# A change to a kernel

A Trainium2 kernel in raw Bass. Each change is traced through the code before it is run; then its result is given, and at the end why.

## The kernel

This version passes the check below. Parts that the changes do not touch are left out, as marked.

~~~python
from collections import Counter
from contextlib import ExitStack
import concourse.bass as bass
from concourse import mybir
ALU = mybir.AluOpType
ACT = mybir.ActivationFunctionType
F32 = mybir.dt.float32
F16 = mybir.dt.float16
I32 = mybir.dt.int32
U32 = mybir.dt.uint32
AX_X = mybir.AxisListType.X
P = 128
SEQS, TOK, D = 16, 512, 256
TT = TOK // P
KT = D // P
HEADS, HD = 16, 16
ATT_SCALE = HD ** -0.5
E, TOPK, GROUPS, TOPG = 16, 4, 4, 2
# ... lines 19 to 29 left out
MARK = 1.0e38
PADS = 8 - TOPK
SMALL = 16 * 5
# ... lines 33 to 39 stand in the diff
RING_X = 4
RING_W = 8
RING_S = 3
RING_F = 1
LATE, FILL = 1.5, 1.2
RING_P = 3
RING_Y = 4
# ... lines 47 to 53 stand in the diff
    out, tile = [], 0
    for ffn in range(2):
# ... lines 56 to 78 stand in the diff
    TAKES = dict(turnA=2, proj=2, second=2, gproj=1, kv=1, z=1, apply=2, regroup=2, out=2, turnR=2, logits=1,
                 rank=1, turn_w=1, small=1, turn_tab=1)
    GIVES = dict(xta_lo=("turnA", ("xta_lo_done",) * 2, lambda k, b: 2 * k + b + 1),
                 gelu=("proj", ("gelu_done",) * 2, lambda k, b: 2 * k + b + 1),
                 add_bias=("second", ("kq_biased",) * 2, lambda k, b: 2 * k + b + 1),
                 gate_bias=("gproj", ("gate_biased",), lambda k, b: k + 1),
                 kv_mask=("kv", ("kv_masked",), lambda k, b: k + 1),
                 mix=("z", ("mix_step",), lambda k, b: MIX_STEPS * k + 1),
                 gate_out=("apply", ("og_done",) * 2, lambda k, b: TT * k + 2 * b + 2),
                 ot=("regroup", ("ot_done",) * 2, lambda k, b: 2 * k + b + 1),
                 residual=("out", ("x2_done",) * 2, lambda k, b: 2 * k + b + 1),
                 xtf_lo=("turnR", ("xtf_hi_done", "xtf_lo_done"), lambda k, b: k + 1),
                 sigmoid=("logits", ("scores_done",), lambda k, b: k + 1),
                 slots=("rank", ("route_step",), lambda k, b: ROUTE_STEPS * k + BASE_AT),
                 w_lo=("turn_w", ("w_lo_done",), lambda k, b: k + 1),
                 w_copy=("turn_w", ("w_copied",), lambda k, b: k + 1),
                 small_lo=("small", ("rt_lo_done",), lambda k, b: k + 1),
                 table=("turn_tab", ("tab_done",), lambda k, b: k + 1))
    def __init__(self, n_weights, n_ffn, n_split):
# ... lines 98 to 103 stand in the diff
        self.banks, self.y_free, self.h_freed_by = {}, {}, {}
        self.rooms = [(i, 0.0) for i in range(RING_X)]
# ... lines 106 to 116 stand in the diff
    def nth(self, name, key):
        return self.order[name, key]
    def walk(self, pieces):
        for name, key in self.steps:
# ... lines 121 to 123 left out
        return next(q for q, st in enumerate(self.stage) if r in st["routings"])
    def stage_of_tile(self, t):
        return next(q for q, st in enumerate(self.stage) if st["tile"] <= t < st["tile"] + st["tiles"])
    def piece(self, name, key, *before):
        p = name, key
        self.begin[p], self.missing[p] = 0.0, 0
        for b in before:
            if b in self.ended:
                self.begin[p] = max(self.begin[p], self.ended[b])
            else:
                self.missing[p] += 1
                self.followers.setdefault(b, []).append(p)
        if not self.missing[p]:
            self.open.append(p)
    def happened(self, p, at):
        self.ended[p] = at
# ... lines 140 to 144 left out
    def lay_out(self):
        piece = self.piece
# ... lines 147 to 161 left out
        for r in range(2 * SEQS):
            self.route_pieces(r)
        for q in range(2 * NC):
            last = self.stage[q]["routings"][-1]
# ... lines 166 to 172 stand in the diff
            self.attention_pieces(n)
            self.sum_pieces("C1", n, n)
            self.sum_pieces("C2", n, SEQS + n)
            piece("store", ("C2", n), ("combine", (SEQS + n, 1)))
        piece("gate", 0)
    def route_pieces(self, r):
        piece, was = self.piece, r > 0
# ... lines 180 to 199 left out
        piece("weights", r, ("slots", r))
        for t in range(TT):
            piece("scatter", (r, t), ("slots", r), *[("next", "scatter", (r, t - 1) if t else (r - 1, TT - 1))] * (was or t > 0))
# ... lines 203 to 209 stand in the diff
        for b in range(2):
            self.piece("combine", (c, b), ("gather", (c, 2 * b + 1)), *[("combine", (c, 0))] * b)
    def attention_pieces(self, n):
        piece, was = self.piece, n > 0
# ... lines 214 to 237 left out
        piece("gate_out", n, ("apply", n))
        piece("regroup", n, ("gate_out", n))
        piece("ot", n, ("regroup", n))
# ... lines 241 to 249 stand in the diff
        freed = self.h_freed_by.get(g - 3)
        piece("silu", g, ("gate", g), *[("h_lo", g - 2)] * (g > 1))
        piece("up", g, ("gate", g), *[("prod", g - 1)] * (g > 0))
# ... lines 253 to 258 left out
            return
        self.h_freed_by[g] = "down", (g, 1)
        for b in range(2):
# ... lines 262 to 268 stand in the diff
                self.evicts.append(("yev", t))
            else:
                piece("shared_sum", (i, b), ("down", (g, b)))
                self.evicts.append(("shared_sum", (i, b)))
    def unit_for(self, at):
# ... lines 274 to 286 stand in the diff
        if name == "gate" or name == "up":
            unit = self.unit_now[key] if name == "gate" else self.units[key]
            return LATE if unit[0] == "shared" else FILL
# ... lines 290 to 292 left out
    def could_begin(self, p):
        name, key = p
        at = max(self.free[self.engine[name]], self.begin[p])
# ... lines 296 to 311 left out
    def put_in_order(self):
        while self.open:
            best = None
            for p in self.open:
                at = self.could_begin(p)
                if at is not None and (best is None or (at, self.rank(p)) < best[:2]):
                    best = at, self.rank(p), p
            if best is None:
                assert self.open == [("gate", len(self.units))], self.open
                break
            at, _, p = best
# ... lines 323 to 336 stand in the diff
        if name in self.GIVES:
            taker, sems, count = self.GIVES[name]
            for b, (bank, _, _, _) in enumerate(self.banks[taker, key]):
                self.idle.append((bank, sems[b], count(k, b), landed))
        if name == "load":
            slot, _ = self.rooms.pop(0)
# ... lines 343 to 348 left out
        if name == "gather" and key[1] % 2 == 0:
            half, freed_by, _ = self.halves.pop(0)
            self.half_of[key[0], key[1] // 2] = half, self.half_count[half], freed_by
            self.half_count[half] += 1
        if name == "combine":
            self.halves.append((self.half_of[key][0], k, landed))
# ... lines 355 to 363 stand in the diff
        self.happened(p, landed)
# ... lines 365 to 371 stand in the diff
def macaron(nc, x, q_w1, q_b1, q_w2, q_b2, k_w1, k_b1, k_w2, k_b2, v_w, v_b, g_w, g_b, p_w, p_b,
            router_w, e_bias, gate_w, up_w, down_w, sh_gate_w, sh_up_w, sh_down_w, out):
    ctx = ExitStack()
    with ctx:
        def sb(name, shape, dt=F32):
            return ctx.enter_context(nc.sbuf_tensor(name, shape, dt))
# ... lines 378 to 381 left out
        groups = [("gu", E), ("gu", E + 1), ("dn", E)]
        groups += [g for e in range(0, E, 2) for g in (("gu", e), ("gu", e + 1), ("dn", e))]
        N_FFN = len(groups)
        groups += [("at", a) for a in (K1, Q1, V, G)]
        N_SPLIT = len(groups)
        groups += [("at2", a) for a in (K2, Q2)] + [("pw", 0)]
        NG = len(groups)
        plan = Plan(NG, N_FFN, N_SPLIT)
        nth, stage = plan.nth, plan.stage
# ... lines 391 to 410 left out
        row0_16 = sb("row0_16", [P, P], F16)
        blockmask = sb("blockmask", [P, P])
        before = sb("before", [P, GROUPS, GROUPS])
        after = sb("after", [P, GROUPS, GROUPS])
        upto = sb("upto", [P, E, E])
        numbers = sb("numbers", [P, 3 * E], I32)
        expert = sb("expert", [P, E])
        slot_steps = sb("slot_steps", [P, E])
        tile_no = sb("tile_no", [P, 1])
        tile_row = sb("tile_row", [P, 1])
        xb = sb("xb", [P, RING_X, TT, D])
        bn = sb("bn", [P, 2, TT, 6])
        mv = sb("mv", [P, 2, TT, 2])
# ... lines 424 to 434 left out
        scores = sb("scores", [P, TT, E])
# ... lines 436 to 441 left out
        second = sb("second", [P, TT * GROUPS])
# ... lines 443 to 451 left out
        base = sb("base", [P, E])
        slots = sb("slots", [P, TT, E])
        slot8 = sb("slot8", [P, TT, 8])
        picked = sb("picked", [P, TT, TOPK, E])
        weight = sb("weight", [P, TT, TOPK])
        wsum = sb("wsum", [P, TT])
        wrec = sb("wrec", [P, TT])
        idx = sb("idx", [P, SEQS, TT, TOPK], U32)
        comb = sb("comb", [P, SEQS, TT, TOPK])
        held = sb("held", [P, E])
        fills = picked[:].rearrange("p t k e -> p (t k) e")
        n_of = sb("n_of", [P, E])
        upto_n = sb("upto_n", [P, E])
        ended = sb("ended", [P, E])
        t_expert = sb("t_expert", [P, 1])
        t_skip = sb("t_skip", [P, 1])
        t_cols = sb("t_cols", [P, 2])
        tiles_max = max(st["tiles"] for st in stage)
        tab = sb("tab", [P, NC, 2, tiles_max], I32)
        ends = sb("ends", [P, len(stage), E], I32)
        xtp = sb("xtp", [P, RING_P, 2 * KT, TOK], F16)
        sp_g = sb("sp_g", [P, 2, TOK])
        h_hi = sb("h_hi", [P, 3, TOK], F16)
        h_lo = sb("h_lo", [P, 3, TOK], F16)
        ybuf = sb("ybuf", [P, RING_Y, 2, D])
        yg = sb("yg", [P, 2, 2, TOPK, D])
        act32 = sb("act32", [P, 3, KT, TOK])
        gate = sb("gate", [P, TT, D])
        kqx = sb("kqx", [P, 2, TT, D])
        soft = sb("soft", [P, 2, TT * D])
        kv = sb("kv", [P, 2, P])
# ... lines 483 to 485 left out
        ot = soft[:, 1].rearrange("p (j h q) -> p j h q", j=2, h=HEADS)
# ... lines 487 to 499 left out
        xd = [nc.dram_tensor(f"xd{i}", [n, ROW], F16) for i, n in enumerate(rows_of[:NC])]
        yd = [nc.dram_tensor(f"yd{i}", [n, D], U32) for i, n in enumerate(rows_of[:NC])]
        zeros = nc.dram_tensor("zeros", [SLOT, ROW], F16)
# ... lines 503 to 545 left out
        zeros_stored = sem("zeros_stored")
        spare_zeroed = [sem(f"spare_zeroed{i}") for i in range(NC)]
        tails_filled = sem("tails_filled")
        scattered = [sem(f"scattered{i}") for i in range(RING_S)]
        xp_loaded = [sem(f"xp_loaded{i}") for i in range(RING_P)]
        gate_done = sem("gate_done")
        up_done = sem("up_done")
# ... lines 553 to 558 left out
        y_stored = [sem(f"y_stored{i}") for i in range(RING_Y)]
# ... lines 560 to 600 left out
        for n, (kind, i) in enumerate(groups):
# ... lines 602 to 627 left out
        def side(taker, key, b=0):
            return side_ps[plan.banks[taker, key][b][0]]
        def side_is_free(pe, taker, key, b=0):
# ... lines 631 to 637 left out
        def rows(stay):
            return xb[:, stay[0]]
        def stay_loaded(engine, stay):
            engine.wait_ge(xb_loaded[stay[0]], 16 * (stay[1] + 1))
        def stay_stored(engine, stay):
            engine.wait_ge(xb_stored[stay[0]], 16 * (stay[1] + 1))
        def combined(engine, c):
# ... lines 645 to 660 stand in the diff
                    head = 8 * half + 4 * b
                    yield (side("regroup", n, b)[64 * half:64 * half + 64, :]
# ... lines 663 to 666 left out
        def _(sp):
            for i, b in enumerate((g_b, k_b2, q_b2)):
                sp.dma_start(row_bias[:, i, :], b.partition_broadcast(P)).then_inc(rows_loaded, 16)
            sp.dma_start(pb_row, p_b.rearrange("(o d) -> o d", o=1)).then_inc(rows_loaded, 16)
            def wload(n):
                if n >= RING_W:
                    sp.wait_ge(w_turned, n - RING_W + 1)
                kind, i = groups[n]
                for (a, b), src in weight_dmas(kind, i):
# ... lines 676 to 680 left out
                    sp.dma_start(dst, src).then_inc(w_loaded[n % RING_W], 16)
            def load(key):
                slot, before = stay = plan.stays[key]
                kind, n = key
                if before:
                    sp.wait_ge(xb_stored[slot], 16 * before)
# ... lines 687 to 692 left out
                sp.dma_start(rows(stay), src).then_inc(xb_loaded[slot], 16)
            def store(key):
                kind, n = key
                if kind == "R":
                    stay, dst = stay_of(n), rview[n]
                    sp.wait_ge(shared_done, nth("shared_sum", (n, 1)) + 1)
                else:
                    stay, dst = plan.stays[key], oview[n]
                    combined(sp, SEQS + n)
                sp.dma_start(dst, rows(stay)).then_inc(xb_stored[stay[0]], 16)
            def zero_rows(i):
# ... lines 704 to 746 stand in the diff
        @block.tensor
        def _(pe):
            def three(out_ap, pairs, more=False):
                n = len(pairs)
                for i, (a_hi, a_lo, b_hi, b_lo) in enumerate(pairs):
                    pe.matmul(out_ap, a_hi, b_hi, start=(i == 0), stop=False)
                    pe.matmul(out_ap, a_hi, b_lo, start=False, stop=False)
                    last = pe.matmul(out_ap, a_lo, b_hi, start=False, stop=(i == n - 1 and not more))
                return last
            def turn_w(n):
# ... lines 757 to 763 left out
                last.then_inc(w_turned, 1)
# ... lines 765 to 771 left out
            def turnR(r):
                pe.wait_ge(xs_hi_done, r + 1)
                pe.wait_ge(xs_lo_done, r + 1)
                for hl in range(2):
# ... lines 776 to 781 left out
                    last.then_inc(turnedR, 1)
            def logits(r):
# ... lines 784 to 792 left out
                last.then_inc(logits_done, 1)
            def rank(r):
# ... lines 795 to 798 left out
                for s in range(1, TT + 1):
                    last = pe.matmul(ps[:, s * E:(TT + 1) * E], ones16[:],
                                     mask[:, 0:TT + 1 - s].rearrange("p t e -> p (t e)"), start=False, stop=(s == TT))
                last.then_inc(rank_done, 1)
            def turn_tab(q):
                pe.wait_ge(table_step, TABLE_STEPS * (q + 1))
                side_is_free(pe, "turn_tab", q)
                ps = side("turn_tab", q)
                for c in range(2):
                    last = pe.transpose(ps[0:1, c * P:(c + 1) * P], t_cols[:, c:c + 1], ident[:])
# ... lines 809 to 823 stand in the diff
            def gate_or_up(g, m, ps):
                kind, i = plan.units[g][:2]
                if kind == "shared":
# ... lines 827 to 830 left out
                    if m:
                        find_next(g)
# ... lines 833 to 843 stand in the diff
                return last
            def gate_(g):
                kind, i = plan.units[g][:2]
# ... lines 847 to 849 left out
                    if i == 0:
                        pe.wait_ge(w_lo_done, 3)
# ... lines 852 to 858 stand in the diff
                    pe.wait_ge(silu_done, g + 1 - GATES)
                gate_or_up(g, 0, gate_ps[g % GATES]).then_inc(gate_done, 1)
            def up(g):
                if g:
                    pe.wait_ge(prod_done, g)
                gate_or_up(g, 1, up_ps).then_inc(up_done, 1)
            def down(key):
# ... lines 866 to 869 left out
                before = plan.y_free[key]
                if before is not None:
# ... lines 872 to 880 stand in the diff
                        last = pe.matmul(dst, h_lo[:, g % 3, c], w_hi, start=False, stop=True)
                    else:
                        c = slice((2 * b + j) * P, (2 * b + j + 1) * P)
                        last = three(dst, [(h_hi[:, (g - 1 + s) % 3, c], h_lo[:, (g - 1 + s) % 3, c],
                                            dn_hi[:, E + s, :], dn_lo[:, E + s, :]) for s in range(SHARED)])
                last.then_inc(down_done, 1)
            def turnA(n):
# ... lines 888 to 890 left out
                for k in range(KT):
# ... lines 892 to 894 left out
                    last.then_inc(turnedA, 1)
# ... lines 896 to 984 left out
        def _(act):
# ... lines 986 to 1024 left out
            def xtf_hi(r):
                act.wait_ge(turnedR, 2 * r + 1)
                if r >= RING_F:
                    act.wait_ge(up_done, shared_over(r - RING_F))
                    act.wait_ge(logits_done, r - RING_F + 1)
                act.activation(flat(xtf[:, r % RING_F, 0]), side("turnR", r, 0)[:].bitcast(F16), ACT.Copy).then_inc(xtf_hi_done, 1)
            def xtf_lo(r):
                act.wait_ge(turnedR, 2 * r + 2)
                if r >= RING_F:
                    act.wait_ge(up_done, shared_over(r - RING_F))
                    act.wait_ge(logits_done, r - RING_F + 1)
                act.activation(flat(xtf[:, r % RING_F, 1]), side("turnR", r, 1)[:].bitcast(F16), ACT.Copy).then_inc(xtf_lo_done, 1)
# ... lines 1037 to 1042 left out
            def h_hi_(g):
                act.wait_ge(prod_done, g + 1)
                if g >= 3:
                    act.wait_ge(down_done, nth(*plan.h_freed_by[g - 3]) + 1)
                act.activation(h_hi[:, g % 3], sp_g[:, g % 2], ACT.Copy).then_inc(hi_done, 1)
            def silu(g):
                act.wait_ge(gate_done, g + 1)
                if g >= 2:
# ... lines 1051 to 1060 stand in the diff
                    act.wait_ge(turnedA, 2 * n + k + 1)
                    if n:
                        act.wait_ge(gproj_done, 2 * n)
                    act.activation(xta[:, 0, k].rearrange("p (j q) -> p j q", j=J16),
                                   side("turnA", n, k)[:].rearrange("p (q j) -> p j q", j=J16), ACT.Copy).then_inc(xta_hi_done, 1)
            def gelu(key):
# ... lines 1067 to 1103 left out
        def _(pool):
            def ready(ins, n):
                ins.then_inc(consts_ready, 1)
                pool.wait_ge(consts_ready, n)
# ... lines 1108 to 1120 left out
            ready(pool.affine_select(out=after[:], in_=one_g, compare_op=ALU.is_ge, fill=0.0, base=-1,
                                     pattern=[[-1, GROUPS], [1, GROUPS]], channel_multiplier=0), 7)
# ... lines 1123 to 1125 left out
            ready(pool.affine_select(out=earlier16[:], in_=ones16[:], compare_op=ALU.is_ge, fill=0.0, base=-1,
                                     pattern=[[1, P]], channel_multiplier=-1), 11)
            ready(pool.affine_select(out=row0_16[:], in_=ones16[:], compare_op=ALU.is_ge, fill=0.0, base=0,
                                     pattern=[[0, P]], channel_multiplier=-1), 12)
            ready(pool.memset(upto[:], 1.0), 13)
            ready(pool.affine_select(out=upto[:], in_=upto[:], compare_op=ALU.is_ge, fill=0.0, base=0,
                                     pattern=[[1, E], [-1, E]], channel_multiplier=0), 14)
            ready(pool.iota(numbers[:, 0:E], pattern=[[1, E]], base=0, channel_multiplier=0), 15)
            ready(pool.iota(numbers[:, E:2 * E], pattern=[[SLOT, E]], base=0, channel_multiplier=0), 16)
            ready(pool.iota(numbers[:, 2 * E:2 * E + 1], pattern=[[0, 1]], base=0, channel_multiplier=1), 17)
            ready(pool.iota(numbers[:, 2 * E + 1:2 * E + 2], pattern=[[0, 1]], base=0, channel_multiplier=SLOT), 18)
            ready(pool.tensor_copy(expert[:], numbers[:, 0:E]), 19)
            ready(pool.tensor_copy(slot_steps[:], numbers[:, E:2 * E]), 20)
            ready(pool.tensor_copy(tile_no[:], numbers[:, 2 * E:2 * E + 1]), 21)
            ready(pool.tensor_copy(tile_row[:], numbers[:, 2 * E + 1:2 * E + 2]), 22)
            ready(pool.memset(mask[:], 0.0), 23)
            ready(pool.memset(pb_hi[:], 0.0), 24)
            ready(pool.memset(pb_lo[:], 0.0), 25)
            ready(pool.memset(ln_eps[:], LN_EPS), 26)
            ready(pool.memset(minus_half[:], -0.5), 27)
            ready(pool.memset(minus_one[:], -1.0), 28)
            ready(pool.memset(yg[:, 0, 0], 0.0), CONSTS)
            def root(which, k):
                pool.wait_ge(stat_step[which], 2 * k + 2)
                pool.tensor_tensor(veps[:, which], mv[:, which, :, 1], ln_eps[:], ALU.add).then_inc(veps_done[which], 1)
                pool.tensor_tensor(minus_mean[:, which], mv[:, which, :, 0], minus_one[:], ALU.mult).then_inc(mean_turned[which], 1)
# ... lines 1152 to 1157 left out
                pool.tensor_tensor(shift[:, which], minus_mean[:, which], rstd[:, which], ALU.mult).then_inc(shift_done[which], 1)
# ... lines 1159 to 1162 left out
            def scatter(key):
# ... lines 1164 to 1169 left out
                for k in range(TOPK):
                    pool.indirect_dma_start(
                        out=xd[q % NC][:, :], out_offset=bass.IndirectOffsetOnAxis(ap=idx[:, r % SEQS, t, k:k + 1], axis=0),
                        in_=xs[:, r % RING_S, t].rearrange("p h d -> p (h d)"), in_offset=None).then_inc(scattered[r % RING_S], 16)
            def gather(key):
# ... lines 1175 to 1182 stand in the diff
                for j in range(TOPK):
                    pool.indirect_dma_start(
                        out=yg[:, half, t % 2, j].bitcast(U32), out_offset=None, in_=yd[q % NC][:, :],
# ... lines 1186 to 1189 left out
        def _(dve):
            dve.wait_ge(consts_ready, CONSTS)
            def small_lo(_):
                dve.wait_ge(rt_hi_done, 1)
                dve.wait_ge(bias_turned, 1)
                dve.scalar_tensor_tensor(out=flat(rt_lo[:]), in0=side("small", 0)[:, 0:KT * E], scalar=W_SCALE, in1=flat(rt_hi[:]),
                                         op0=ALU.mult, op1=ALU.subtract).then_inc(rt_lo_done, 1)
                dve.wait_ge(pb_hi_done, 1)
                dve.scalar_tensor_tensor(out=pb_lo[0:1, :], in0=pb_row, scalar=W_SCALE, in1=pb_hi[0:1, :],
                                         op0=ALU.mult, op1=ALU.subtract).then_inc(pb_lo_done, 1)
                dve.wait_ge(small_loaded, SMALL)
            def w_lo(n):
                dve.wait_ge(w_hi_done, n + 1)
                hi, lo = resident(n)
                dve.scalar_tensor_tensor(out=lo, in0=side("turn_w", n)[:], scalar=W_SCALE, in1=hi,
                                         op0=ALU.mult, op1=ALU.subtract).then_inc(w_lo_done, 1)
# ... lines 1206 to 1211 left out
                def link(i, ins):
                    ins.then_inc(stat_step[which], 1)
                    dve.wait_ge(stat_step[which], 2 * k + i)
# ... lines 1215 to 1289 left out
                    dve.tensor_scalar(base[:], expert[:], float(stage[q]["region"]), 1.0, ALU.mult, ALU.add).then_inc(base_set, 1)
# ... lines 1291 to 1301 left out
            def weights_(r):
# ... lines 1303 to 1307 left out
                dve.tensor_scalar(wsum[:], wsum[:], 1e-20, None, ALU.add).then_inc(weight_step, 1)
# ... lines 1309 to 1313 left out
            def table_cols(q):
                region = float(stage[q]["region"])
                def link(k, ins):
                    ins.then_inc(table_step, 1)
                    dve.wait_ge(table_step, TABLE_STEPS * q + k)
                dve.wait_ge(route_step, ROUTE_STEPS * (last_route[q] + 1))
                if q:
                    dve.wait_ge(tab_turned, q)
                dve.tensor_scalar(ends[0:1, q], base[0:1, :], -1.0, None, ALU.add).then_inc(ends_done, 1)
                link(1, dve.tensor_scalar(held[:], expert[:], region, 1.0, ALU.mult, ALU.add))
                link(2, dve.tensor_tensor(held[:], base[:], held[:], ALU.subtract))
                link(3, dve.tensor_tensor(fills, held[:].unsqueeze(2).broadcast_to([P, E, E]),
                                          slot_steps[:].unsqueeze(1).broadcast_to([P, E, E]), ALU.is_gt))
                link(4, dve.tensor_reduce(n_of[:], fills, AX_X, ALU.add))
                link(5, dve.tensor_tensor(fills, n_of[:].unsqueeze(1).broadcast_to([P, E, E]), upto[:], ALU.mult))
                link(6, dve.tensor_reduce(upto_n[:], fills, AX_X, ALU.add))
                link(7, dve.tensor_scalar(ended[:], upto_n[:], tile_no[:, 0:1], None, ALU.is_le))
                link(8, dve.tensor_reduce(t_expert[:], ended[:], AX_X, ALU.add))
                link(9, dve.tensor_tensor(ended[:], ended[:], n_of[:], ALU.mult))
                link(10, dve.tensor_reduce(t_skip[:], ended[:], AX_X, ALU.add))
                link(11, dve.tensor_scalar(t_skip[:], t_skip[:], -float(SLOT), tile_row[:, 0:1], ALU.mult, ALU.add))
                dve.tensor_scalar(t_cols[:, 0:1], t_expert[:], float(E - 1), None, ALU.min)
                link(12, dve.scalar_tensor_tensor(out=t_cols[:, 1:2], in0=t_expert[:], scalar=region, in1=t_skip[:],
                                                  op0=ALU.mult, op1=ALU.add))
            def table(q):
                dve.wait_ge(tab_turned, q + 1)
                dve.tensor_copy(tab[0:1, q % NC], side("turn_tab", q)[0:1, 0:2 * P].rearrange("p (c i) -> p c i", c=2)[:, :, 0:tiles_max]
                                ).then_inc(tab_done, 1)
            def prod(g):
                dve.wait_ge(up_done, g + 1)
                dve.wait_ge(silu_done, g + 1)
                dve.scalar_tensor_tensor(out=sp_g[:, g % 2], in0=up_ps[:], scalar=INV_W, in1=sp_g[:, g % 2],
                                         op0=ALU.mult, op1=ALU.mult).then_inc(prod_done, 1)
            def h_lo_(g):
                dve.wait_ge(hi_done, g + 1)
                dve.tensor_tensor(h_lo[:, g % 3], sp_g[:, g % 2], h_hi[:, g % 3], ALU.subtract).then_inc(lo_done, 1)
            def shared_sum(key):
# ... lines 1351 to 1355 left out
                dve.scalar_tensor_tensor(out=part, in0=down_ps[k % DOWNS][:], scalar=HALF * INV_W, in1=part,
                                         op0=ALU.mult, op1=ALU.add).then_inc(shared_done, 1)
# ... lines 1358 to 1399 left out
                dve.tensor_tensor(kv[:], side("kv", n)[:, 0:D].rearrange("p (h m) -> p h m", h=2),
                                  blockmask[:].unsqueeze(1).broadcast_to([P, 2, P]), ALU.mult).then_inc(kv_masked, 1)
            def mix(n):
                def link(k, ins):
                    ins.then_inc(mix_step, 1)
                    dve.wait_ge(mix_step, MIX_STEPS * n + k)
# ... lines 1406 to 1451 left out
~~~

## The check

Each version is built for the chip and then run in the instruction-level simulator with its race detector on. The run must end, and the outputs must be finite and agree with the reference within bounds. A version can fail by a data race, a semaphore race, a deadlock, NaN or inf, wrong values, a read of memory that it has not written, or a refusal by the build. The simulator fills memory that was never written with NaN and refuses most reads of bytes that still belong to an earlier tile. The race detector takes semaphore waits and drains, with what follows from them, as order. Queue order serves between TensorE's matmuls and transposes, except in the row-tile case below; on another engine it does not order a compute instruction's write after an earlier compute instruction's read, whatever the distance. It also counts as data races, when nothing orders them, two engines on one PSUM bank and 32-partition quadrant, reads included; two matmuls from different row tiles of one tiling mode into one bank and quadrant; and two Pool instructions in which different Q7 cores both read or both write the same 16 partitions, the cores being counted from each operand's start partition. A wait on an engine's compute instruction covers its earlier compute instructions. Most reads of SBUF or PSUM bytes last written under another tensor's name are refused, padding included.

## Change 1, to the kernel above

~~~diff
--- before.py
+++ after.py
@@ -33,7 +33,8 @@
 ROWS = 16 * 4
 K1, Q1, V, G = range(4)
 K2, Q2 = range(2)
-SLOT = 256
+SLOT = 128
+QUAD = TOK // SLOT
 ROW = 2 * D
 CHUNKS = (3, 5, 5, 3)
 NC = len(CHUNKS)
@@ -47,7 +48,7 @@
 GATES, DOWNS, SIDES = 2, 1, 4
 ROUTE_STEPS = 27
 ROUTED_AT, BASE_AT, IDX_AT = 16, 18, 21
-MIX_STEPS = 4
+MIX_STEPS = 6
 TABLE_STEPS = 12
 CONSTS = 29
 def stages():
@@ -56,23 +57,23 @@
         first = SEQS * ffn
         for n in CHUNKS:
             tiles = (n * TOK * TOPK + E * (SLOT - 1)) // SLOT
-            tiles += tiles % 2
+            tiles += -tiles % QUAD
             out.append(dict(routings=range(first, first + n), region=n * TOK + SLOT, tile=tile, tiles=tiles))
             first, tile = first + n, tile + tiles
     return out
 class Plan:
     WEIGHT = dict(
-        SP=dict(wload=0.5, load=0.5, store=0.5, zero_rows=1.0, tails=16.0, xload=3.0, ystore=0.7),
-        PE=dict(turn_w=0.5, small=0.3, turnR=1.0, logits=1.3, rank=0.4, turn_tab=0.3, gate=1.5, up=1.5, down=0.75,
-                turnA=1.8, proj=2.6, second=3.6, gproj=1.3, kv=1.9, z=0.5, apply=1.9, regroup=1.8, out=4.5),
-        ACT=dict(small_hi=1.2, w_hi=0.63, w_copy=0.63, norm=1.8, normA=1.8, xs_hi=1.03, xtf_hi=1.03, xtf_lo=1.03, sigmoid=0.7, silu=0.65,
-                 h_hi=0.63, yev=0.63, xta_hi=1.2, gelu=1.9, absolute=1.05, softplus=6.0, gate_gelu=3.0, ot=2.8),
-        POOL=dict(rootR=0.6, rootA=0.6, scatter=4.1, gather=4.1),
-        DVE=dict(small_lo=0.8, w_lo=0.69, group_p=1.0, stats=2.1, xs_lo=1.25, scores=0.9, groups=2.0, experts=3.2,
-                 slots=2.0, weights=2.2, table_cols=3.5, table=0.3, prod=0.7, h_lo=0.7, shared_sum=0.7, combine=3.7,
-                 statsA=2.1, xta_lo=1.4, add_bias=1.4, gate_bias=0.7, finish=1.25,
-                 kv_mask=0.45, mix=1.6, gate_out=1.9, residual=1.4))
-    SETTLE = dict(wload=3.0, load=3.0, store=3.0, zero_rows=8.0, tails=3.0, xload=3.5, ystore=3.0, scatter=3.0, gather=3.0)
+        SP=dict(wload=0.5, load=0.5, store=0.5, zero_rows=1.0, tails=2.7, xload=2.8, ystore=0.9),
+        PE=dict(turn_w=0.9, small=0.4, turnR=1.2, logits=0.9, rank=0.4, turn_tab=0.5, gate=1.6, up=1.6, down=0.85,
+                turnA=1.2, proj=3.0, second=4.0, gproj=1.6, kv=2.5, z=0.6, apply=2.2, regroup=1.2, out=6.0),
+        ACT=dict(small_hi=0.6, w_hi=0.6, w_copy=0.6, norm=2.1, normA=2.1, xs_hi=1.05, xtf_hi=1.03, xtf_lo=1.03, sigmoid=0.9,
+                 silu=0.62, h_hi=0.63, yev=0.62, xta_hi=1.2, gelu=2.0, absolute=1.05, softplus=5.5, gate_gelu=1.9, ot=3.6),
+        POOL=dict(rootR=1.7, rootA=1.7, scatter=5.1, gather=5.1),
+        DVE=dict(small_lo=0.6, w_lo=0.69, group_p=0.5, stats=1.85, xs_lo=1.25, scores=0.8, groups=1.85, experts=2.3,
+                 slots=1.5, weights=2.2, table_cols=3.7, table=0.3, prod=0.7, h_lo=0.7, shared_sum=0.7, combine=3.3,
+                 statsA=1.85, xta_lo=1.4, add_bias=1.4, gate_bias=0.7, finish=1.25,
+                 kv_mask=0.45, mix=3.0, gate_out=1.45, residual=1.4))
+    MOVES = dict(wload=0.8, load=1.6, store=1.6, zero_rows=7.0, tails=2.0, xload=2.9, ystore=0.85, scatter=1.7, gather=1.7)
     RANK = dict(down=0, silu=0, yev=0, prod=0, rootR=0, rootA=0)
     EARLY = ("stats", "norm", "xs_hi", "xs_lo", "turnR", "xtf_hi", "xtf_lo", "logits", "sigmoid", "scores", "groups",
              "experts", "rank", "slots", "weights")
@@ -98,6 +99,7 @@
         self.engine = {name: e for e, pieces in self.WEIGHT.items() for name in pieces}
         self.weight = {name: w for pieces in self.WEIGHT.values() for name, w in pieces.items()}
         self.free = dict.fromkeys(self.WEIGHT, 0.0)
+        self.moved = 0.0
         self.steps, self.count, self.order, self.ended = [], Counter(), {}, {}
         self.begin, self.missing, self.followers, self.open = {}, {}, {}, []
         self.idle = [(b, None, 0, 0.0) for b in range(SIDES)]
@@ -106,11 +108,11 @@
         self.stays, self.stay_count = {}, [0] * RING_X
         self.halves = [(i, None, 0.0) for i in range(2)]
         self.half_of, self.half_count = {}, [0, 0]
-        self.units, self.unit_of_pair, self.evicts = [], {}, []
-        self.next_pair = self.next_shared = 0
+        self.units, self.unit_of_quad, self.evicts = [], {}, []
+        self.next_quad = self.next_shared = 0
         self.unit_now = {}
         self.stage = stages()
-        self.pairs = sum(st["tiles"] for st in self.stage) // 2
+        self.quads = sum(st["tiles"] for st in self.stage) // QUAD
         self.n_weights, self.n_ffn, self.n_split = n_weights, n_ffn, n_split
         self.lay_out()
         self.put_in_order()
@@ -166,7 +168,8 @@
             piece("table_cols", q, ("weights", last))
             piece("turn_tab", q, ("table_cols", q))
             piece("table", q, ("turn_tab", q))
-            piece("tails", q, ("table_cols", q), ("zero_rows", 0))
+            for e in range(0, E, 4):
+                piece("tails", (q, e), ("table_cols", q), ("zero_rows", 0), *[("next", "tails", (q, e - 4))] * (e > 0))
         for p in range(RING_P):
             self.xload_piece(p)
         for n in range(SEQS):
@@ -203,7 +206,7 @@
         piece("store", ("R", r), ("shared_sum", (r, 1)))
     def sum_pieces(self, kind, n, c):
         st = self.stage[self.stage_of(c)]
-        self.piece("load", (kind, n), ("ystore", st["tile"] + st["tiles"] - 1), ("store", ("R", c)),
+        self.piece("load", (kind, n), ("ystore", (st["tile"] + st["tiles"]) // 2 - 1), ("store", ("R", c)),
                    *[("next", "load", (kind, n - 1))] * (n > 0))
         for t in range(TT):
             self.piece("gather", (c, t), ("load", (kind, n)), *[("next", "gather", (c, t - 1))] * (t > 0))
@@ -241,9 +244,9 @@
         piece("out", n, ("ot", n))
         piece("residual", n, ("out", n))
     def xload_piece(self, p):
-        q = self.stage_of_tile(2 * p)
+        q = self.stage_of_tile(QUAD * p)
         last = self.stage[q]["routings"][-1]
-        self.piece("xload", p, ("table", q), ("tails", q), ("scatter", (last, TT - 1)), ("zero_rows", q % NC),
+        self.piece("xload", p, ("table", q), ("tails", (q, E - 4)), ("scatter", (last, TT - 1)), ("zero_rows", q % NC),
                    *[("next", "xload", p - 1)] * (p > 0))
     def unit_pieces(self, g, unit):
         piece, kind, i = self.piece, *unit[:2]
@@ -262,7 +265,7 @@
             before = self.evicts[-DOWNS:][:1] if len(self.evicts) >= DOWNS else []
             self.y_free[g, b] = before[0] if before else None
             piece("down", (g, b), ("h_lo", g), *before, *[("down", (g, 0))] * b)
-            if kind == "pair":
+            if kind == "quad":
                 t = 2 * i + b
                 piece("yev", t, ("down", (g, b)), *[("ystore", t - RING_Y)] * (t >= RING_Y), *[("next", "yev", t - 1)] * (t > 0))
                 piece("ystore", t, ("yev", t), *[("next", "ystore", t - 1)] * (t > 0))
@@ -274,13 +277,13 @@
         if self.units and self.units[-1][0] == "shared" and self.units[-1][2] == 0:
             return at, ("shared", self.units[-1][1], 1)
         best = None
-        r, p = self.next_shared, self.next_pair
+        r, p = self.next_shared, self.next_quad
         if r < 2 * SEQS and ("xtf_lo", r) in self.ended and ("xtf_hi", r) in self.ended and ("w_lo", 2) in self.ended:
             best = max(at, self.ended["xtf_lo", r], self.ended["xtf_hi", r], self.ended["w_lo", 2]), ("shared", r, 0)
-        if p < self.pairs and ("xload", p) in self.ended and ("w_lo", self.n_ffn - 1) in self.ended:
+        if p < self.quads and ("xload", p) in self.ended and ("w_lo", self.n_ffn - 1) in self.ended:
             start = max(at, self.ended["xload", p], self.ended["w_lo", self.n_ffn - 1])
             if best is None or start < best[0]:
-                best = start, ("pair", p)
+                best = start, ("quad", p)
         return best
     def rank(self, p):
         name, key = p
@@ -323,14 +326,20 @@
             self.open.remove(p)
             self.put(p, at)
         self.span = max(self.free.values())
-        assert not any(self.missing.values()) and len(self.units) == self.pairs + 4 * SEQS
+        assert not any(self.missing.values()) and len(self.units) == self.quads + 4 * SEQS
     def put(self, p, at):
         name, key = p
         k = self.order[p] = self.count[name]
         self.count[name] += 1
         self.steps.append(p)
-        end = self.free[self.engine[name]] = at + self.weight[name]
-        landed = end + self.SETTLE.get(name, 0.25)
+        weight = self.weight[name]
+        if name == "down" and self.units[key[0]][0] == "shared":
+            weight *= 2
+        end = self.free[self.engine[name]] = at + weight
+        landed = end + 0.25
+        if name in self.MOVES:
+            self.moved = max(self.moved, at + 0.4) + self.MOVES[name]
+            landed = max(end, self.moved) + 2.0
         if name in self.TAKES:
             n = self.TAKES[name]
             self.banks[p], self.idle = self.idle[:n], self.idle[n:]
@@ -355,9 +364,9 @@
         if name == "gate":
             unit = self.unit_now[key]
             self.units.append(unit)
-            if unit[0] == "pair":
-                self.unit_of_pair[unit[1]] = key
-                self.next_pair += 1
+            if unit[0] == "quad":
+                self.unit_of_quad[unit[1]] = key
+                self.next_quad += 1
             else:
                 self.next_shared += unit[2]
             self.unit_pieces(key, unit)
@@ -365,7 +374,7 @@
         self.happened(("next", *p), end)
         if name == "up":
             unit = self.units[key]
-            if unit[0] == "pair" and unit[1] + RING_P < self.pairs:
+            if unit[0] == "quad" and unit[1] + RING_P < self.quads:
                 self.xload_piece(unit[1] + RING_P)
             if unit[0] == "shared" and unit[2] == 1:
                 self.happened(("shared_up", unit[1]), landed)
@@ -645,16 +654,13 @@
             engine.wait_ge(comb_done, 8 * (nth("combine", (c, 1)) + 1))
         def slot_uses(t, ring):
             return [(t - i) // ring + 1 if t >= i else 0 for i in range(ring)]
-        def unit_tiles(g):
-            kind, i = plan.units[g][:2]
-            return (2 * i, 2 * i + 1)
         def tab_of(p, column):
-            q = plan.stage_of_tile(2 * p)
-            i = 2 * p - stage[q]["tile"]
-            return tab[0:1, q % NC, column, i:i + 2]
+            q = plan.stage_of_tile(QUAD * p)
+            i = QUAD * p - stage[q]["tile"]
+            return tab[0:1, q % NC, column, i:i + QUAD]
         def shared_over(r):
             return plan.units.index(("shared", r, 1)) + 1
-        unit_of_pair = plan.unit_of_pair
+        unit_of_quad = plan.unit_of_quad
         def quarters(n, b):
             for half in range(2):
                 for j1 in range(2):
@@ -704,43 +710,43 @@
                 block_of_zeros = yg[:, 0, 0].rearrange("p k d -> p (k d)").bitcast(F16)[:, 0:2 * ROW]
                 if i == 0:
                     sp.wait_ge(consts_ready, CONSTS)
-                    sp.dma_start(zeros[:, :].rearrange("(p j) c -> p (j c)", j=2), block_of_zeros).then_inc(zeros_stored, 16)
+                    sp.dma_start(zeros[:, :], block_of_zeros[:, 0:ROW]).then_inc(zeros_stored, 16)
                 spare = xd[i][E * stage[i]["region"]:rows_of[i], :]
-                sp.dma_start(spare.rearrange("(p b j) c -> p b (j c)", b=E, j=2),
-                             block_of_zeros.unsqueeze(1).broadcast_to([P, E, 2 * ROW])).then_inc(spare_zeroed[i], 16)
-            def tails(q):
+                sp.dma_start(spare.rearrange("(p b j) c -> p b (j c)", b=E // 2, j=2),
+                             block_of_zeros.unsqueeze(1).broadcast_to([P, E // 2, 2 * ROW])).then_inc(spare_zeroed[i], 16)
+            def tails(key):
+                q, e = key
                 sp.wait_ge(ends_done, q + 1)
                 if q == 0:
                     sp.wait_ge(zeros_stored, 16)
-                for e in range(0, E, 4):
-                    _, rows4 = nc.values_load_multi_w_load_instructions(
-                        ends[0:1, q, e:e + 4], engines=[mybir.EngineType.SP], min_val=0, max_val=E * stage[q]["region"] - SLOT,
-                        skip_runtime_bounds_check_because="an expert's rows end within its region, a tile before the next one's")
-                    for row in rows4:
-                        sp.dma_start(xd[q % NC][bass.ds(row, SLOT), :], zeros[:, :]).then_inc(tails_filled, 16)
+                _, found = nc.values_load_multi_w_load_instructions(
+                    ends[0:1, q, e:e + 4], engines=[mybir.EngineType.SP], min_val=0, max_val=E * stage[q]["region"] - SLOT,
+                    skip_runtime_bounds_check_because="an expert's rows end within its region, a tile before the next one's")
+                for row in found:
+                    sp.dma_start(xd[q % NC][bass.ds(row, SLOT), :], zeros[:, :]).then_inc(tails_filled, 16)
             row_of = {}
             def xload(p):
-                q = plan.stage_of_tile(2 * p)
-                if 2 * p == stage[q]["tile"]:
+                q = plan.stage_of_tile(QUAD * p)
+                if QUAD * p == stage[q]["tile"]:
                     sp.wait_ge(tab_done, q + 1)
                     sp.wait_ge(tails_filled, 16 * E * (q + 1))
                     sp.wait_ge(spare_zeroed[q % NC], 16)
                     for i, uses in enumerate(slot_uses(last_route[q], RING_S)):
                         sp.wait_ge(scattered[i], 256 * uses)
                 if p >= RING_P:
-                    sp.wait_ge(up_done, unit_of_pair[p - RING_P] + 1)
-                _, found = nc.values_load_multi_w_load_instructions(
+                    sp.wait_ge(up_done, unit_of_quad[p - RING_P] + 1)
+                _, row_of[p] = nc.values_load_multi_w_load_instructions(
                     tab_of(p, 1), engines=[mybir.EngineType.SP], min_val=0, max_val=rows_of[q] - SLOT,
                     skip_runtime_bounds_check_because="the table holds first rows of whole tiles")
-                for a in range(2):
-                    row_of[2 * p + a] = found[a]
-                    sp.dma_start(xtp[:, p % RING_P, :, a * SLOT:(a + 1) * SLOT], xd[q % NC][bass.ds(found[a], SLOT), :],
+                for a, row in enumerate(row_of[p]):
+                    sp.dma_start(xtp[:, p % RING_P, :, a * SLOT:(a + 1) * SLOT], xd[q % NC][bass.ds(row, SLOT), :],
                                  transpose=True).then_inc(xp_loaded[p % RING_P], 16)
             def ystore(t):
-                q = plan.stage_of_tile(t)
+                q = plan.stage_of_tile(2 * t)
                 sp.wait_ge(yev_done, t + 1)
-                sp.dma_start(yd[q % NC][bass.ds(row_of.pop(t), SLOT), :].rearrange("(j p) c -> p j c", j=2),
-                             ybuf[:, t % RING_Y].bitcast(U32)).then_inc(y_stored[t % RING_Y], 16)
+                for j in range(2):
+                    sp.dma_start(yd[q % NC][bass.ds(row_of[t // 2][2 * (t % 2) + j], SLOT), :],
+                                 ybuf[:, t % RING_Y, j].bitcast(U32)).then_inc(y_stored[t % RING_Y], 16)
             plan.walk(dict(wload=wload, load=load, store=store, zero_rows=zero_rows, tails=tails, xload=xload, ystore=ystore))
             for slot in range(RING_X):
                 sp.wait_ge(xb_stored[slot], 16 * plan.stay_count[slot])
@@ -809,15 +815,15 @@
                 last.then_inc(tab_turned, 1)
             expert_of = {}
             def find_experts(p):
-                q = plan.stage_of_tile(2 * p)
-                if 2 * p == stage[q]["tile"]:
+                q = plan.stage_of_tile(QUAD * p)
+                if QUAD * p == stage[q]["tile"]:
                     pe.wait_ge(tab_done, q + 1)
                 _, expert_of[p] = nc.values_load_multi_w_load_instructions(
                     tab_of(p, 0), engines=[mybir.EngineType.PE], min_val=0, max_val=E - 1,
                     skip_runtime_bounds_check_because="the table's experts are bounded to the last one")
             def find_next(g):
                 kind, i = plan.units[g + 1][:2] if g + 1 < len(plan.units) else (None, None)
-                if kind == "pair" and 2 * i != stage[plan.stage_of_tile(2 * i)]["tile"]:
+                if kind == "quad" and QUAD * i != stage[plan.stage_of_tile(QUAD * i)]["tile"]:
                     find_experts(i)
             def w_of(tensor, e, m, k):
                 return tensor[:, bass.ds(e, 1), m, k].rearrange("p e o -> p (e o)")
@@ -833,11 +839,11 @@
                     for k in range(KT):
                         last = pe.matmul(ps[:], gu_lo[:, e, m, k], xtf[:, i % RING_F, 0, k], start=False, stop=(k == KT - 1))
                     return last
-                for a in range(2):
+                for a in range(QUAD):
                     e = expert_of[i][a]
                     c = slice(a * SLOT, (a + 1) * SLOT)
                     xp = xtp[:, i % RING_P, :, c]
-                    if m and a:
+                    if m and a == 2:
                         find_next(g)
                     last = three(ps[:, c], [(w_of(gu_hi, e, m, k), w_of(gu_lo, e, m, k), xp[:, k], xp[:, KT + k])
                                             for k in range(KT)])
@@ -852,7 +858,7 @@
                 else:
                     if i not in expert_of:
                         find_experts(i)
-                    pe.wait_ge(xp_loaded[i % RING_P], 32 * (i // RING_P + 1))
+                    pe.wait_ge(xp_loaded[i % RING_P], 16 * QUAD * (i // RING_P + 1))
                     if i == 0:
                         pe.wait_ge(w_lo_done, N_FFN)
                 if g >= GATES:
@@ -872,9 +878,9 @@
                     pe.wait_ge(yev_done if before[0] == "yev" else shared_done, nth(*before) + 1)
                 for j in range(2):
                     dst = down_ps[nth("down", key) % DOWNS][:, j * D:(j + 1) * D]
-                    if kind == "pair":
-                        e = expert_of[i][b]
-                        c = slice(b * SLOT + j * P, b * SLOT + (j + 1) * P)
+                    if kind == "quad":
+                        e = expert_of[i][2 * b + j]
+                        c = slice((2 * b + j) * P, (2 * b + j + 1) * P)
                         w_hi, w_lo = (w[:, bass.ds(e, 1), :].rearrange("p e o -> p (e o)") for w in (dn_hi, dn_lo))
                         pe.matmul(dst, h_hi[:, g % 3, c], w_hi, start=True, stop=False)
                         pe.matmul(dst, h_hi[:, g % 3, c], w_lo, start=False, stop=False)
@@ -1051,10 +1057,10 @@
                     act.wait_ge(lo_done, g - 1)
                 act.activation(sp_g[:, g % 2], gate_ps[g % GATES][:], ACT.Silu, scale=INV_W).then_inc(silu_done, 1)
             def yev(t):
-                k = nth("down", (unit_of_pair[t // 2], t % 2))
+                k = nth("down", (unit_of_quad[t // 2], t % 2))
                 act.wait_ge(down_done, k + 1)
                 if t >= RING_Y:
-                    act.wait_ge(y_stored[t % RING_Y], 16 * (t // RING_Y))
+                    act.wait_ge(y_stored[t % RING_Y], 32 * (t // RING_Y))
                 act.activation(flat(ybuf[:, t % RING_Y]), down_ps[k % DOWNS][:], ACT.Copy).then_inc(yev_done, 1)
             def xta_hi(n):
                 for k in range(KT):
@@ -1175,8 +1181,8 @@
                 c, t = key
                 q = plan.stage_of(c)
                 if c == stage[q]["routings"][0] and t == 0:
-                    for i, uses in enumerate(slot_uses(stage[q]["tile"] + stage[q]["tiles"] - 1, RING_Y)):
-                        pool.wait_ge(y_stored[i], 16 * uses)
+                    for i, uses in enumerate(slot_uses((stage[q]["tile"] + stage[q]["tiles"]) // 2 - 1, RING_Y)):
+                        pool.wait_ge(y_stored[i], 32 * uses)
                 half, _, freed_by = plan.half_of[c, t // 2]
                 if freed_by is not None and t % 2 == 0:
                     pool.wait_ge(comb_done, 8 * (freed_by + 1))
~~~

### Trace

1. The hunks, in the diff's order.
 - `SLOT` 256→128, new `QUAD` = 4: row tile size, and every iota, table and DMA built from it.
 - `MIX_STEPS` 4→6: the target values on `mix_step`.
 - `stages()`: `tiles` is rounded to a multiple of 4.
 - `WEIGHT`, `MOVES` (for `SETTLE`), `moved`, and the doubled shared `down`: planned order only.
 - `quads` for `pairs`; `tails` split into four pieces per stage; load depends on ystore `(tile + tiles)//2 - 1`.
 - `tab_of` returns 4 entries; `unit_tiles` is removed.
 - `zero_rows`, `tails`, `xload`, `ystore`: DMA shapes and the counts of `xp_loaded` and `y_stored`.
 - PE: four experts per unit in gate, up and down.
 - ACT `yev` and POOL `gather`: `y_stored` in units of 32.

2. Tile counts. For n=3, (3·2048 + 16·127)//128 = 8176//128 = 63, rounded to 64. For n=5, 12272//128 = 95, rounded to 96. Stages start at tiles 0, 64, 160, 256 and then 320, with 640 in total and 160 quads. `tiles_max` = 96 fits the 128 columns that `turn_tab` makes. All starts divide by 4, so no quad straddles a stage.

3. Spare tiles. Could an unused table entry run past the spare rows? At least 48 of the 64 tiles are used for n=3 and 80 of 96 for n=5, so at most 16 are spare. The spare DMA pattern `(p b j)` with b=8, j=2 covers 128·8·2 = 2048 rows = 16·128. The old pattern covered 128·16·2 = 4096 = 16·256. Sixteen tiles either way, though the definition of `rows_of` is left out.

4. Expert tile count. `n_of` sums `held > slot_steps` over 16 steps, so it stops at 16 tiles = 2048 rows, while a five-routing stage has 2560 tokens. An expert taking more than 2048 of 2560 tokens would lose tiles. The mean is 10240/16 = 640 rows, so this needs a strong skew; the drawn inputs are not shown. It stays a small doubt about values.

5. Tails. `ends` is the row after an expert's last, at most region·e + 512n. Adding 128 gives at most region·(e+1), because `region=n*TOK + SLOT`. Sixteen DMAs per stage still raise `tails_filled` by 256, which matches `16 * E * (q + 1)`. The piece `("tails", (q, E - 4))` comes after the other three through `next` links, and xload depends on it. `zeros` is now [128, 512], filled from `block_of_zeros[:, 0:ROW]`, the same shape.

6. xload. Four transposes of [128, 512] F16 fill `xtp[:, p % RING_P, :, a*128:(a+1)*128]`. Each adds 16, so a quad adds 64. PE waits `16 * QUAD * (i // RING_P + 1)`: 64 for i=0, 64 for i=1 and i=2, 128 for i=3. Slot reuse waits on `up_done` for the earlier quad's unit, whose four experts all read before that increment. The transposes all issue from SP, so they remain one stream.

7. ystore and readers. A y index t covers tiles 2t and 2t+1; `row_of[t // 2][2 * (t % 2) + j]` gives t=0: 0,1; t=1: 2,3; t=2: quad 1, entries 0,1. Two DMAs give 32 per t. `yev` at t=4 waits 32 on slot 0, and at t=319 waits 32·79 on slot 3, which holds 79 earlier uses. Gather for stage 0 uses last t = 31, hence 8 uses per slot and 256; the producer gives 8·32 = 256. These agree.

8. PE. In `down`, tile 2b+j uses `expert_of[i][2 * b + j]` and the 128 columns of that tile, matching xload's `a`. `find_next` at `a == 2` loads only the next quad within the same stage; otherwise `gate_` calls `find_experts` after `tab_done`. Each accumulation in `ps[:, c]` finishes before the next starts in its bank, and shares no columns with it, so a later `start` clearing bits harms no open group, in line with the zero-region rule in the Trainium skill's PSUM page.

9. Registers. `row_of` is no longer popped, so SP keeps values for all quads in Python. `expert_of` was already kept in the passing kernel for every pair on PE, so retention alone has a passing counterpart. Live values per engine about double; the allocator's limit is not shown.

10. `MIX_STEPS`. The printed link in `mix` is `ins.then_inc(mix_step, 1)` followed by `dve.wait_ge(mix_step, MIX_STEPS * n + k)`. Which hunk adds increments to `mix`? None: the last hunk ends in `gather`, and the body of `mix` is unchanged. How many increments has that body? The rest of it is left out, but the passing constant bounds it. With fewer than 4 per call, n=1 would have waited for more than it got. With more than 4, the targets at n=1 would have been met by n=0's increments, leaving links unordered and freeing the z bank early. So four per call fits the passing version.

11. Running it with 6. At n=0 the link waits go up to 4, all met, so `mix_step` ends at 4. If the first link of `mix` is numbered 1, then at n=1 it raises `mix_step` to 5 and waits for 6·1+1 = 7. The increments for 6 and 7 would then stand behind this wait on the same DVE queue, so DVE would stop there. A consumer waiting for a whole call's steps would stop even earlier, at 6 with only 4 given. Also, a taker that reuses the z bank waits for `MIX_STEPS * k + 1` through `GIVES`, which for k=1 is 7.

12. Could the hidden body scale with the constant, as a loop over `MIX_STEPS`? That would close the gap, but the printed `link(k, ins)` form matches the hand-numbered links of `table_cols`, whose `TABLE_STEPS` is a count of written lines. It remains the one way out.

13. Weighing. The tile, DMA and semaphore recounts for SLOT=128 agree. The skewed-expert limit and the registers are only possible faults. The `mix_step` target that outruns its increments is met on every schedule at the second sequence at the latest, before any later stage. The forecast is a hang with DVE waiting for 7 while the semaphore holds 5.

Verdict before the run: it deadlocks (chance of passing: 20 in 100).

### Result

The version read memory that it had not written, or went out of bounds.

~~~text
OOBError: RegAP byte_offset=46137344 out of bounds for memref xd1 with byte size max_offset=46137344
~~~

## Trying a fix

Step 4 found this fault. For xd1, 46137344 bytes is row 45056 = 16·2688 + 16·128, hence spare tile 16. Without a cap, 96 - 80 leaves at most spares 0 to 15. A repair must count steps 16 to 19 too, without assuming free SBUF.

~~~diff
--- before.py
+++ after.py
@@ -39,4 +39,5 @@
 CHUNKS = (3, 5, 5, 3)
 NC = len(CHUNKS)
+MORE = max(CHUNKS) * QUAD - E
 RING_X = 4
 RING_W = 8
@@ -50,5 +51,5 @@
 ROUTED_AT, BASE_AT, IDX_AT = 16, 18, 21
 MIX_STEPS = 6
-TABLE_STEPS = 12
+TABLE_STEPS = 16
 CONSTS = 29
 def stages():
@@ -1332,13 +1333,18 @@
                                           slot_steps[:].unsqueeze(1).broadcast_to([P, E, E]), ALU.is_gt))
                 link(4, dve.tensor_reduce(n_of[:], fills, AX_X, ALU.add))
-                link(5, dve.tensor_tensor(fills, n_of[:].unsqueeze(1).broadcast_to([P, E, E]), upto[:], ALU.mult))
-                link(6, dve.tensor_reduce(upto_n[:], fills, AX_X, ALU.add))
-                link(7, dve.tensor_scalar(ended[:], upto_n[:], tile_no[:, 0:1], None, ALU.is_le))
-                link(8, dve.tensor_reduce(t_expert[:], ended[:], AX_X, ALU.add))
-                link(9, dve.tensor_tensor(ended[:], ended[:], n_of[:], ALU.mult))
-                link(10, dve.tensor_reduce(t_skip[:], ended[:], AX_X, ALU.add))
-                link(11, dve.tensor_scalar(t_skip[:], t_skip[:], -float(SLOT), tile_row[:, 0:1], ALU.mult, ALU.add))
+                link(5, dve.tensor_scalar(held[:], held[:], -float(E * SLOT), None, ALU.add))
+                link(6, dve.tensor_tensor(fills[:, :, 0:MORE], held[:].unsqueeze(2).broadcast_to([P, E, MORE]),
+                                          slot_steps[:, 0:MORE].unsqueeze(1).broadcast_to([P, E, MORE]), ALU.is_gt))
+                link(7, dve.tensor_reduce(upto_n[:], fills[:, :, 0:MORE], AX_X, ALU.add))
+                link(8, dve.tensor_tensor(n_of[:], n_of[:], upto_n[:], ALU.add))
+                link(9, dve.tensor_tensor(fills, n_of[:].unsqueeze(1).broadcast_to([P, E, E]), upto[:], ALU.mult))
+                link(10, dve.tensor_reduce(upto_n[:], fills, AX_X, ALU.add))
+                link(11, dve.tensor_scalar(ended[:], upto_n[:], tile_no[:, 0:1], None, ALU.is_le))
+                link(12, dve.tensor_reduce(t_expert[:], ended[:], AX_X, ALU.add))
+                link(13, dve.tensor_tensor(ended[:], ended[:], n_of[:], ALU.mult))
+                link(14, dve.tensor_reduce(t_skip[:], ended[:], AX_X, ALU.add))
+                link(15, dve.tensor_scalar(t_skip[:], t_skip[:], -float(SLOT), tile_row[:, 0:1], ALU.mult, ALU.add))
                 dve.tensor_scalar(t_cols[:, 0:1], t_expert[:], float(E - 1), None, ALU.min)
-                link(12, dve.scalar_tensor_tensor(out=t_cols[:, 1:2], in0=t_expert[:], scalar=region, in1=t_skip[:],
+                link(16, dve.scalar_tensor_tensor(out=t_cols[:, 1:2], in0=t_expert[:], scalar=region, in1=t_skip[:],
                                                   op0=ALU.mult, op1=ALU.add))
             def table(q):
~~~

Subtracting 2048 and comparing with the first four steps extends the count to 20 tiles, the most that 2560 rows need. Used tiles then number at least 80, so every table row stays inside xd1. No buffer is added, and sixteen links match `TABLE_STEPS`. The main risk is `MIX_STEPS` = 6 against the left-out body of `mix`, which could still deadlock behind the first fault; the extra links themselves carry little risk. Chance of passing: 66 in 100.

The patched version deadlocked.

~~~text
DeadlockException: Deadlock detected!
simulate(): machine quiescent with 11 timeline(s) still parked — deadlock:
  Core 0: PE waits for DVE, DVE waits for PE.
  Core 0: PE is stuck at I-21392 (EventSemaphore, just before kernel.py:958): mix_step (Sem204) is 4 and must be >= 6. DVE I-64361 (TensorScalarPtr, kernel.py:1419) would add 1, but comes 126 instructions after I-64155, where DVE is stuck; 59 more instructions would add to it.
  Core 0: DVE is stuck at I-64155 (TensorTensor, kernel.py:1431): apply_done (Sem205) is 0 and must be >= 1. PE I-21396 (Matmult, kernel.py:958) would add 1, but comes 4 instructions after I-21392, where PE is stuck; 31 more instructions would add to it.
[cut]
~~~

### A second try, on top of the first

The run shows that the out-of-bounds fault is gone and that a second fault, which it hid, now shows. PE stops at I-21392 because `mix_step` is 4 and must be 6. DVE has gone past the first sequence's mix and waits for `apply_done` 1, which PE can only give later; the next increment of `mix_step` comes 126 instructions behind that wait. So one call of `mix` adds four, as step 10 counted, while `MIX_STEPS` = 6 is likely what sets PE's target for a whole call. The line `MIX_STEPS = 6` set this off, since no hunk gives `mix` two more links. A repair has to make the constant equal the increments. Putting that one line back does so for PE's wait, the link targets and the `GIVES` count `MIX_STEPS * k + 1` together; nothing of the smaller tiles needs 6.

~~~diff
--- before.py
+++ after.py
@@ -50,5 +50,5 @@
 ROUTE_STEPS = 27
 ROUTED_AT, BASE_AT, IDX_AT = 16, 18, 21
-MIX_STEPS = 6
+MIX_STEPS = 4
 TABLE_STEPS = 16
 CONSTS = 29
~~~

With 4, PE's target for the first sequence is met by the four increments that DVE has made, so `apply` can run and DVE goes on; later targets grow by four per call as in the passing version. The remaining risk is a third fault, in the attention phase or the later stages: a race on a shared bank, or values. The recounts of tiles and DMA counts agree, so passing is likely. Chance of passing: 85 in 100.

The patched version passed the check.

The last run passes, so both faults are cured: the table counts up to 20 tiles per expert, and `mix_step` targets rise by four. The two patches were tried together at the end, and the patched version was not run on a chip. The cost is four more DVE links per table, and the `MIX_STEPS` line of the change is taken back. That PE's target comes from `MIX_STEPS` was read into a left-out line. `SLOT` = 128 and the four-tile units stay.

## Why change 1 failed

A count made by comparing with fixed steps has to reach the largest load. `slot_steps` has only `E` = 16 steps, so `n_of` stops at 2048 rows with `SLOT` = 128, while an expert may hold 5·512 = 2560. Before the change 16·256 = 4096 covered that. Three-routing stages (1536 rows) cannot reach the cap, which agrees with `xd1` being named. The inputs are not printed, but this cap is the only printed way to bring the total below 80 tiles.

The second fault has its own rule: a target for a whole call must equal the increments that one call makes. The deadlock message lists one pending increment and 59 more; with the 4 made, that is 64 = 16·4, four for each of `SEQS` = 16 calls. `MIX_STEPS` = 4 matched this before the change. Both rules come from the code and the messages.

By the code a chip would be harmed too: an expert's tiles past its sixteenth are never computed, `xload` and `ystore` address past their tensors where the total falls below 80 tiles, and the wait for 6 cannot end.

The trace in hindsight. Step 4 found the cap, then closed it as "a small doubt about values" on the mean of 640 rows, assuming mild skew. `region=n*TOK + SLOT` is sized for one expert taking every token, so 2560 against 2048 was the bound to test. Step 3 took "80 of 96" as used without applying that cap. Subtracting the lost tiles from the total carries the spare index past 15, out of `xd`, rather than only changing values.

Steps 10 and 11 were right that one call of `mix` adds four, and step 11 named the stop that came: a consumer waiting for 6 with only 4 given. Step 13 forecast the other one, DVE waiting for 7 with the semaphore at 5; that needs the second sequence, which was not reached. It also placed the hang "before any later stage", but the loads of a later stage, on `xd1`, failed first and hid it. Its statement that the tile recounts agree was false as well, since the count in `n_of` had not been carried over to the smaller tiles.

To carry over. When a tile size shrinks, recheck every count made by comparing against a fixed number of tile steps at the largest load the buffers allow, and carry an undercount through to the addresses computed from its sum. When a constant counts a call's increments, change it only together with the lines that make them.
